# Interleaving the probability and row transposes with the first FFN layer's matmuls on the tensor engine

A Trainium2 kernel in raw Bass, reviewed for correctness before it was run.

## The reference

~~~python
import numpy as np
import jax
import jax.numpy as jnp
def _softmax(x, axis=-1):
    return jax.nn.softmax(x, axis=axis)
def _gelu(x):
    return jax.nn.gelu(x, approximate=True)
def _silu(x):
    return jax.nn.silu(x)
def _sigmoid(x):
    return jax.nn.sigmoid(x)
def _layernorm(x, axis=-1, eps=1e-05):
    m = jnp.mean(x, axis=axis, keepdims=True)
    v = jnp.var(x, axis=axis, keepdims=True)
    return (x - m) / jnp.sqrt(v + eps)
def _scatter_add(tgt, idx, src, axis=0):
    return tgt.at[idx].add(src)
def _segment_sum(src, seg, n):
    return jax.ops.segment_sum(src, seg, n)
kernel_name = 'mk_flamingo_gated_d1_seqx_r4_1e13eb'
def setup_inputs(seed: int=0):
    np.random.seed(seed)
    _w = jnp.asarray
    def _rec_inputs():
        import jax
        import jax.numpy as jnp
        _rk = jax.random.key(seed)
        x = -0.0002928 + 1 * jax.random.normal(jax.random.fold_in(_rk, 1), (2, 1024, 256), jnp.float32)
        _lenS = 1024 - jax.random.randint(jax.random.fold_in(_rk, 7), (2,), 0, max(1, 1024 // 4) + 1, jnp.int32)
        _lenS2 = 77 - jax.random.randint(jax.random.fold_in(_rk, 8), (2,), 0, max(1, 77 // 4) + 1, jnp.int32)
        _ctx_1024P = jax.random.normal(jax.random.fold_in(_rk, 11), (2, 16, 256), jnp.float32)
        _ctx_1024c = jax.random.dirichlet(jax.random.fold_in(_rk, 511), 0.3 * jnp.ones((16,), jnp.float32), (2, 77))
        _ctx_1024t = jnp.einsum('bsk,bkd->bsd', _ctx_1024c, _ctx_1024P)
        _ctx_1024t = _ctx_1024t * jax.lax.rsqrt(jnp.mean(jnp.square(_ctx_1024t)) + 1e-12) * 0.953939
        ctx_1024 = -1.52775e-05 + 0.999936 * (_ctx_1024t + 0.3 * jax.random.normal(jax.random.fold_in(_rk, 611), (2, 77, 256), jnp.float32))
        _g = jax.random.normal(jax.random.fold_in(_rk, 9001), (2, 1), jnp.float32)
        _g = jnp.sign(_g) * jnp.maximum(jnp.abs(_g), 1.0) + (_g == 0) * 1.0
        g_xattn = _g[0]
        g_ffn = _g[1]
        return (x, ctx_1024, g_xattn, g_ffn)
    x, ctx_1024, g_xattn, g_ffn = _rec_inputs()
    def _L0_xattn_setup():
        import jax, jax.numpy as jnp
        import numpy as np
        DIM = 256
        NUM_HEADS = 8
        HEAD_DIM = 64
        INNER = NUM_HEADS * HEAD_DIM
        key = jax.random.key(seed)
        ks = jax.random.split(key, 7)
        B, N, M = (8, 128, 1024)
        x = jax.random.normal(ks[0], (B, N, DIM), dtype=jnp.float32)
        context = jax.random.normal(ks[1], (B, M, DIM), dtype=jnp.float32)
        s_in = 1.0 / np.sqrt(DIM)
        s_inner = 1.0 / np.sqrt(INNER)
        Wq = jax.random.normal(ks[2], (DIM, INNER), dtype=jnp.float32) * s_in
        Wk = jax.random.normal(ks[3], (DIM, INNER), dtype=jnp.float32) * s_in
        Wv = jax.random.normal(ks[4], (DIM, INNER), dtype=jnp.float32) * s_in
        Wo = jax.random.normal(ks[5], (INNER, DIM), dtype=jnp.float32) * s_inner
        bo = jax.random.normal(ks[6], (DIM,), dtype=jnp.float32) * 0.01
        return {'x': x, 'context': context, 'Wq': Wq, 'Wk': Wk, 'Wv': Wv, 'Wo': Wo, 'bo': bo}
    _L0_xattn_all = _L0_xattn_setup()
    _L0_xattn_in = {k: v for k, v in _L0_xattn_all.items() if k in ('Wq', 'Wk', 'Wv', 'Wo', 'bo')}
    del _L0_xattn_all
    def _L0_ffn_setup():
        import jax, jax.numpy as jnp
        import numpy as np
        def fixed_quant(x, width, frac_width):
            scale = jnp.float32(2.0 ** frac_width)
            imax = jnp.float32(2 ** (width - 1) - 1)
            imin = jnp.float32(-2 ** (width - 1))
            return jnp.clip(jnp.round(x * scale), imin, imax) / scale
        IN_F, HID_F, OUT_F = (256, 1024, 256)
        B, S = (4, 512)
        ACT_Q = (8, 4)
        W_Q = (8, 6)
        BIAS_Q = (8, 6)
        def quantized_linear(x, w, b):
            xq = fixed_quant(x, *ACT_Q)
            wq = fixed_quant(w, *W_Q)
            bq = fixed_quant(b, *BIAS_Q)
            return jnp.einsum('bsi,oi->bso', xq, wq) + bq
        def quantized_relu(x):
            return jax.nn.relu(fixed_quant(x, *ACT_Q))
        key = jax.random.key(seed)
        k_x, k_w1, k_b1, k_w2, k_b2 = jax.random.split(key, 5)
        x = jax.random.normal(k_x, (B, S, IN_F), dtype=jnp.float32)
        w1 = jax.random.normal(k_w1, (HID_F, IN_F), dtype=jnp.float32) / np.sqrt(IN_F)
        b1 = jax.random.normal(k_b1, (HID_F,), dtype=jnp.float32) / np.sqrt(IN_F)
        w2 = jax.random.normal(k_w2, (OUT_F, HID_F), dtype=jnp.float32) / np.sqrt(HID_F)
        b2 = jax.random.normal(k_b2, (OUT_F,), dtype=jnp.float32) / np.sqrt(HID_F)
        return {'x': x, 'w1': w1, 'b1': b1, 'w2': w2, 'b2': b2}
    _L0_ffn_all = _L0_ffn_setup()
    _L0_ffn_in = {k: v for k, v in _L0_ffn_all.items() if k in ('w1', 'b1', 'w2', 'b2')}
    del _L0_ffn_all
    return {'x': x, 'ctx_1024': ctx_1024, 'g_xattn': g_xattn, 'g_ffn': g_ffn, 'L0_xattn_Wq': _L0_xattn_in['Wq'], 'L0_xattn_Wk': _L0_xattn_in['Wk'], 'L0_xattn_Wv': _L0_xattn_in['Wv'], 'L0_xattn_Wo': _L0_xattn_in['Wo'], 'L0_xattn_bo': _L0_xattn_in['bo'], 'L0_ffn_w1': _L0_ffn_in['w1'], 'L0_ffn_b1': _L0_ffn_in['b1'], 'L0_ffn_w2': _L0_ffn_in['w2'], 'L0_ffn_b2': _L0_ffn_in['b2']}
def reference(x, ctx_1024, g_xattn, g_ffn, L0_xattn_Wq, L0_xattn_Wk, L0_xattn_Wv, L0_xattn_Wo, L0_xattn_bo, L0_ffn_w1, L0_ffn_b1, L0_ffn_w2, L0_ffn_b2):
    import jax
    import jax.numpy as jnp
    def _L0_xattn_ref(x, context, Wq, Wk, Wv, Wo, bo):
        import jax, jax.numpy as jnp
        import numpy as np
        DIM = 256
        NUM_HEADS = 8
        HEAD_DIM = 64
        INNER = NUM_HEADS * HEAD_DIM
        B, N, _ = x.shape
        M = context.shape[1]
        scale = HEAD_DIM ** (-0.5)
        q = (x @ Wq).reshape(B, N, NUM_HEADS, HEAD_DIM).transpose(0, 2, 1, 3)
        k = (context @ Wk).reshape(B, M, NUM_HEADS, HEAD_DIM).transpose(0, 2, 1, 3)
        v = (context @ Wv).reshape(B, M, NUM_HEADS, HEAD_DIM).transpose(0, 2, 1, 3)
        attn = jax.nn.softmax(jnp.einsum('bhnd,bhmd->bhnm', q, k) * scale, axis=-1)
        out = jnp.einsum('bhnm,bhmd->bhnd', attn, v)
        out = out.transpose(0, 2, 1, 3).reshape(B, N, INNER)
        return out @ Wo + bo
    def _L0_ffn_ref(x, w1, b1, w2, b2):
        import jax, jax.numpy as jnp
        import numpy as np
        def fixed_quant(x, width, frac_width):
            scale = jnp.float32(2.0 ** frac_width)
            imax = jnp.float32(2 ** (width - 1) - 1)
            imin = jnp.float32(-2 ** (width - 1))
            return jnp.clip(jnp.round(x * scale), imin, imax) / scale
        IN_F, HID_F, OUT_F = (256, 1024, 256)
        B, S = (4, 512)
        ACT_Q = (8, 4)
        W_Q = (8, 6)
        BIAS_Q = (8, 6)
        def quantized_linear(x, w, b):
            xq = fixed_quant(x, *ACT_Q)
            wq = fixed_quant(w, *W_Q)
            bq = fixed_quant(b, *BIAS_Q)
            return jnp.einsum('bsi,oi->bso', xq, wq) + bq
        def quantized_relu(x):
            return jax.nn.relu(fixed_quant(x, *ACT_Q))
        h = quantized_linear(x, w1, b1)
        h = quantized_relu(h)
        out = quantized_linear(h, w2, b2)
        return out
    x = x + jnp.tanh(g_xattn[0]) * _L0_xattn_ref(_layernorm(x, axis=-1), ctx_1024, L0_xattn_Wq, L0_xattn_Wk, L0_xattn_Wv, L0_xattn_Wo, L0_xattn_bo)
    x = x + jnp.tanh(g_ffn[0]) * _L0_ffn_ref(_layernorm(x, axis=-1), L0_ffn_w1, L0_ffn_b1, L0_ffn_w2, L0_ffn_b2)
    return x
_drawn_inputs = setup_inputs
def setup_inputs(seed=0):
    import zlib
    import numpy as np
    out = dict(_drawn_inputs(seed))
    spreads = {}
    factors = {'L0_xattn_bo': 4.159}
    for name, (base, spread) in spreads.items():
        noise = np.random.default_rng([zlib.crc32(name.encode()), seed]).standard_normal(out[name].shape)
        drawn = base * np.exp(spread * noise) if base else spread * noise
        out[name] = jnp.asarray(drawn.astype(out[name].dtype))
    for name, factor in factors.items():
        out[name] = (out[name] * factor).astype(out[name].dtype)
    return out
~~~

## The kernel before

This version passed the check below.

Parts that the change does not touch are left out, as marked.

~~~python
from contextlib import ExitStack
import concourse.bass as bass
from concourse import mybir
ALU = mybir.AluOpType
ACT = mybir.ActivationFunctionType
AX = mybir.AxisListType
F32 = mybir.dt.float32
BF16 = mybir.dt.bfloat16
F32R = mybir.dt.float32r
I8 = mybir.dt.int8
P = 128
B, N, D = 2, 1024, 256
M = 77
H, HD = 8, 64
INNER = H * HD
F = 1024
DK = D // P
PAIRS = H // 2
HALF = H // 2 * M
HM = H * M
MP = 2 * M
MW = 80
VW = 2 * MW
HMP = H * MW
MC = HMP // P
FC = F // P
TB = N // P
TILES = B * TB
TP = TILES // 2
SCALE = float(HD) ** -0.5
EPS = 1e-5
AQ, WQ = 16.0, 64.0
EARLY = 4
WARM = (5, 2)
assert M < MW and HMP % P == 0 and VW % 32 == 0
U_PIECES = ((0, 0, 128, 0, 0),
            (1, 0, 32, 0, 128), (1, 32, 32, 1, 0), (1, 64, 64, 1, 32),
# ... lines 38 to 40 left out
PARTS = ((0, 0), (0, 1), (1, 0))
def flamingo_kernel(nc, x, ctx_in, g_xattn, g_ffn, wq, wk, wv, wo, bo, w1, b1, w2, b2, out):
    x_v = x.rearrange("b (p t) d -> p b t d", p=P)
    out_v = out.rearrange("b (p t) d -> p b t d", p=P)
    with ExitStack() as stack:
        def sb(name, shape, dt=F32):
            return stack.enter_context(nc.sbuf_tensor(name, shape, dt))
        def ps(name, shape):
            return stack.enter_context(nc.psum_tensor(name, shape, F32))
        def sem(name):
            return stack.enter_context(nc.semaphore(name))
        x_sb = sb("x_sb", [P, TILES, D])
        ctx_sb = sb("ctx_sb", [M, B, D])
        wq_sb = sb("wq_sb", [P, DK, INNER])
        wk_sb = sb("wk_sb", [P, DK, INNER])
        wv_sb = sb("wv_sb", [P, DK, INNER])
        wo_sb = sb("wo_sb", [P, PAIRS, D])
        w1_sb = sb("w1_sb", [P, FC, D])
        w2_sb = sb("w2_sb", [P, DK, F])
        bo_pad = sb("bo_pad", [P, D])
        g_sb = sb("g_sb", [P, 2])
        b1_sb = sb("b1_sb", [P, FC])
        b2_sb = sb("b2_sb", [1, D])
        ident = sb("ident", [P, P])
        ident_b = sb("ident_b", [P, P], BF16)
        bo_at = sb("bo_at", [P, P])
        first_row = sb("first_row", [P, P], BF16)
        warm = sb("warm", [P, 512], BF16)
        mhalf = sb("mhalf", [P, 2])
        ctxT = sb("ctxT", [P, DK, MP])
        wqT = sb("wqT", [P, PAIRS, D])
        kz = sb("kz", [P, B, PAIRS, MP])
        vz = sb("vz", [P, B, PAIRS, VW])
        a_sb = sb("a_sb", [P, 2, B, DK, HM], F32R)
        u_sb = sb("u_sb", [P, 2, B * MC, D], F32R)
        w1q = sb("w1q", [P, FC, D], I8)
        w2q = sb("w2q", [P, DK, F], I8)
        w1T = sb("w1T", [P, DK, F], BF16)
        w2T = sb("w2T", [P, FC, D], BF16)
        b1q = sb("b1q", [P, FC], I8)
# ... lines 81 to 89 left out
        nb1 = sb("nb1", [P, TILES])
        xn = sb("xn", [P, 2, D])
        xT = sb("xT", [P, 2, 2, DK, P], F32R)
        mx = sb("mx", [P, 2, H])
        probs = sb("probs", [P, 2, HMP])
        den = sb("den", [P, 2, H])
        rden = sb("rden", [P, 2, H])
# ... lines 97 to 103 left out
        yq = sb("yq", [P, 2, D], I8)
        x2T = sb("x2T", [P, TP, DK, 2, P], BF16)
        hid_q = sb("hid_q", [P, 4, 512], I8)
        hid = sb("hid", [P, TP, FC, 2, P], BF16)
        sc_ps = ps("sc_ps", [P, 2, 512])
        tr_ps = ps("tr_ps", [P, 1024])
        h_ps = ps("h_ps", [P, 2, 512])
        of_ps = ps("of_ps", [P, 2, 512])
        pT_ps = tr_ps[:, 0:HMP]
        xT_ps = tr_ps[:, HMP:HMP + D]
        attn_ps = of_ps[:, 0, 0:D]
        yT_ps = of_ps[:, 0, D:D + P // 2]
# ... lines 116 to 122 left out
        def yT_of(T):
            return yT_last[T] if T in yT_last else yT_ps
        def ffn_of(T):
            return ffn_last[T] if T in ffn_last else ffn_ps
        def head_blocks(z, j, q):
            at = q * (z.shape[3] // 2)
            return z[HD * q:HD * q + HD, :, 2 * j:2 * j + 2, at:at + M].rearrange("p b c m -> p c b m")
        def probs_v(T):
            return probs[:, T % 2, :].rearrange("p (h m) -> p h m", m=MW)[:, :, 0:M]
        def pair_bank(j, q):
            return tr_ps[HD * q:HD * q + HD, 512 * j:512 * j + 2 * MP].rearrange("p (c b m) -> p c b m", c=2, b=B)
        a_banks = {(0, 0): sc_ps[:, :, 0:HALF], (0, 1): of_ps[:, :, 0:HALF],
                   (1, 0): h_ps[:, :, 0:HALF], (1, 1): h_ps[:, :, 0:HALF]}
        def a_of(b, c, part):
            return a_sb[:, part, b, c, :].rearrange("p (a m) -> p a m", a=2)
        def u_of(b, n, part):
            return u_sb[:, part, MC * b + 2 * n:MC * b + min(2 * n + 2, MC), :].rearrange("p c n -> p (c n)")
        u_banks = {(0, 0): h_ps[:, 0, :], (0, 1): h_ps[:, 1, :], (0, 2): ffn_ps,
                   (1, 0): h_ps[:, 0, :], (1, 1): h_ps[:, 1, :], (1, 2): h_ps[:, 0, 0:D]}
        x_in = [sem(f"x_in{j}") for j in range(4)]
        ctx_in_sb = sem("ctx_in_sb")
# ... lines 144 to 151 left out
        v_psum, v01_ready, v23_ready = sem("v_psum"), sem("v01_ready"), sem("v23_ready")
        u_psum, u_high, u_ready = sem("u_psum"), sem("u_high"), sem("u_ready")
        tg_ready = sem("tg_ready")
        w1_rounded, w2_rounded, wT_psum, w1T_ready, w2T_ready = (sem(n) for n in (
            "w1_rounded", "w2_rounded", "wT_psum", "w1T_ready", "w2T_ready"))
        b1_step, b1_ready, b2_step, b2_ready = sem("b1_step"), sem("b1_ready"), sem("b2_step"), sem("b2_ready")
        st1_done, mv1_ready, ve1_ready, pow1_done, rstd1_ready = (sem(n) for n in (
            "st1_done", "mv1_ready", "ve1_ready", "pow1_done", "rstd1_ready"))
        xn_ready, xT_psum, xT_high, xT_ready = sem("xn_ready"), sem("xT_psum"), sem("xT_high"), sem("xT_ready")
        scores_ready, max_ready, centered, exp_done = sem("scores_ready"), sem("max_ready"), sem("centered"), sem("exp_done")
        den_ready, rden_ready, probs_ready = sem("den_ready"), sem("rden_ready"), sem("probs_ready")
        pT_psum, pT_high, pT_free, pT_low = sem("pT_psum"), sem("pT_high"), sem("pT_free"), sem("pT_low")
        attn_psum, x1_ready = sem("attn_psum"), sem("x1_ready")
        st2_done, mv2_ready, ve2_ready, rstd2_ready, nb2_ready = (sem(n) for n in (
            "st2_done", "mv2_ready", "ve2_ready", "rstd2_ready", "nb2_ready"))
        yq_ready, yT_psum, x2T_ready = sem("yq_ready"), sem("yT_psum"), sem("x2T_ready")
        hid_psum, hid_rounded, hid_last, hid_ready = sem("hid_psum"), sem("hid_rounded"), sem("hid_last"), sem("hid_ready")
        ffn_psum, result_ready, stored = sem("ffn_psum"), sem("result_ready"), sem("stored")
        block = stack.enter_context(nc.Block())
        def live(T):
            return 0 <= T < TILES
        @block.sync
        def _(sp):
# ... lines 175 to 202 left out
        def _(pool):
            nc.gpsimd.memset(ident[:, :], 0.0).then_inc(zeroed, 1)
            nc.gpsimd.memset(bo_at[:, :], 0.0).then_inc(zeroed, 1)
            nc.gpsimd.memset(first_row[:, :], 0.0).then_inc(zeroed, 1)
            pool.wait_ge(zeroed, 3)
            nc.gpsimd.affine_select(out=ident[:, :], in_=ident[:, :], compare_op=ALU.not_equal, fill=1.0, base=0,
                                    pattern=[[-1, P]], channel_multiplier=1).then_inc(ident_set, 1)
            pool.wait_ge(ident_set, 1)
            nc.gpsimd.tensor_copy(ident_b[:, :], ident[:, :]).then_inc(consts, 1)
            nc.gpsimd.memset(bo_at[0:1, M:M + 1], 1.0).then_inc(consts, 1)
            nc.gpsimd.memset(first_row[0:1, :], 1.0).then_inc(consts, 1)
# ... lines 214 to 227 left out
            def normalise_first(T):
                pool.wait_ge(rstd1_ready, T // 2 + 1)
                if T >= 2:
                    pool.wait_ge(xT_psum, T - 1)
                nc.gpsimd.tensor_scalar(xn[:, T % 2, :], x_sb[:, T, :], rstd1[:, T:T + 1], nb1[:, T:T + 1],
                                        ALU.mult, ALU.add).then_inc(xn_ready, 1)
            def softmax_scale(T):
# ... lines 235 to 254 left out
            def hidden_widen(k):
                p, half = k // 2, k % 2
                for n in range(2):
                    if k == FC * 2 - 1 and n == 1:
                        pool.wait_ge(hid_last, 1)
                    else:
                        pool.wait_ge(hid_rounded, 2 * k + n + 1)
                    c = 4 * half + 2 * n
                    nc.gpsimd.tensor_copy(hid[:, p, c:c + 2, :, :].rearrange("p c i r -> p (c i r)"),
                                          hid_q[:, (2 * k + n) % 4, :]).then_inc(hid_ready, 1)
# ... lines 265 to 283 left out
            for s in range(TILES + 4):
                if live(s - 1):
                    normalise_second(s - 1)
                if s == 0:
# ... lines 288 to 290 left out
                if s < EARLY:
                    probsT_low(s)
                if live(s + 1):
                    softmax_scale(s + 1)
                if s == 2:
# ... lines 296 to 299 left out
                if 0 <= s - 4:
                    hidden_widen(s - 4)
                if live(s + 4):
                    normalise_first(s + 4)
        @block.scalar
        def _(act):
            def xT_copy(T):
                act.wait_ge(xT_psum, T + 1)
                nc.scalar.copy(xT[:, T % 2, 0, :, :].rearrange("p c n -> p (c n)"), xT_ps).then_inc(xT_high, 1)
            def exponentials(T):
                act.wait_ge(centered, T + 1)
                nc.scalar.activation(probs_v(T), probs_v(T), ACT.Exp, scale=SCALE).then_inc(exp_done, 1)
            def a_copy(b, c):
                act.wait_ge(a_psum, DK * b + c + 1)
                nc.scalar.copy(a_of(b, c, 0), a_banks[b, c]).then_inc(a_high, 1)
            def u_copy(b, n):
                act.wait_ge(u_psum, 3 * b + n + 1)
                nc.scalar.copy(u_of(b, n, 0), u_banks[b, n]).then_inc(u_high, 1)
            def pT_copy(T):
                act.wait_ge(pT_psum, T + 1)
                nc.scalar.copy(pT[:, T % 2, 0, :], pT_ps).then_inc(pT_high, 1)
                if T < EARLY:
                    if T > 0:
                        act.wait_ge(pT_low, T)
                    nc.scalar.copy(pT_full[:, :], pT_ps).then_inc(pT_free, 1)
            def hidden_round(k, n):
                p, half = k // 2, k % 2
                act.wait_ge(hid_psum, 2 * k + n + 1)
                if 2 * k + n >= 4:
                    act.wait_ge(hid_ready, 2 * k + n - 3)
                for c in range(2):
                    chunk = 4 * half + 2 * n + c
                    ins = nc.scalar.activation(hid_q[:, (2 * k + n) % 4, D * c:D * c + D], h_ps[:, n, D * c:D * c + D],
                                               ACT.Relu, bias=b1z[:, chunk:chunk + 1])
                ins.then_inc(hid_rounded, 1)
            def rowsT_second(T):
                act.wait_ge(yT_psum, T + 1)
                nc.scalar.copy(x2T[:, T // 2, :, T % 2, :],
                               yT_of(T).bitcast(I8).rearrange("p (r c) -> p c r", c=DK)).then_inc(x2T_ready, 1)
            def round_weights(w_in, w_sb, w_q, done):
                act.wait_ge(w_in, 16)
# ... lines 341 to 344 left out
            def w1T_copy():
                act.wait_ge(wT_psum, 1)
                src = wT_ps.bitcast(I8).rearrange("p (n c) -> p c n", c=DK)
                for c in range(DK):
                    nc.scalar.activation(w1T[:, c, :], src[:, c, :], ACT.Copy, scale=1 / WQ).then_inc(w1T_ready, 1)
            def w2T_copy():
                act.wait_ge(wT_psum, 2)
# ... lines 352 to 355 left out
            act.wait_ge(ctxT_psum, 1)
            nc.scalar.copy(ctxT[:, :, :].rearrange("p c n -> p (c n)"), sc_ps[:, 0, 0:DK * MP]).then_inc(ctxT_ready, 1)
            act.wait_ge(kz_zero, 1)
            act.wait_ge(k_psum, 1)
            for q in range(2):
                nc.scalar.copy(head_blocks(kz, 0, q), pair_bank(0, q)).then_inc(k01_ready, 1)
            for j in range(2):
                act.wait_ge(wqT_psum, j + 1)
                nc.scalar.copy(wqT[:, 2 * j:2 * j + 2, :].rearrange("p c n -> p (c n)"), h_ps[:, j, :]).then_inc(wqT_ready, 1)
            a_copy(0, 0)
            a_copy(0, 1)
            act.wait_ge(xT_psum, 2)
            nc.scalar.copy(xT[:, :, 0, :, :].rearrange("p i c n -> p i (c n)"),
                           h_ps[:, 0, :].rearrange("p (i n) -> p i n", i=2)).then_inc(xT_high, 2)
            act.wait_ge(vz_zero, 1)
            act.wait_ge(v_psum, 1)
# ... lines 372 to 379 left out
            for s in range(TILES):
                if live(s + 1):
                    exponentials(s + 1)
                pT_copy(s)
                if live(s + 3):
                    xT_copy(s + 3)
                if s == 0:
# ... lines 387 to 418 left out
        def _(dve):
# ... lines 420 to 422 left out
            for i in range(2):
                pads = probs[:, i, :].rearrange("p (h m) -> p h m", m=MW)
                nc.vector.memset(pads[:, 1:H, M:MW], 0.0).then_inc(pad_set, 1)
                nc.vector.memset(pads[:, 0, M:M + 1], 1.0).then_inc(pad_set, 1)
                nc.vector.memset(pads[:, 0, M + 1:MW], 0.0).then_inc(pad_set, 1)
            def stats_first(j):
                dve.wait_ge(x_in[min(j, 2) if j < 4 else 3], 16)
                for T in (2 * j, 2 * j + 1):
                    nc.vector.bn_stats(st1[:, T, :], x_sb[:, T, :]).then_inc(st1_done, 1)
                for T in (2 * j, 2 * j + 1):
                    dve.wait_ge(st1_done, T + 1)
                    nc.vector.bn_aggr(mv1[:, T, :], st1[:, T, :]).then_inc(mv1_ready, 1)
            def center(T):
                i = T % 2
                dve.wait_ge(scores_ready, T + 1)
                nc.vector.tensor_reduce(mx[:, i, :].rearrange("p (a h) -> p a h", a=2), sc_v, AX.X,
                                        ALU.max).then_inc(max_ready, 1)
                dve.wait_ge(max_ready, T + 1)
                if T >= 2:
                    dve.wait_ge(pT_psum, T - 1)
                nc.vector.tensor_tensor(probs_v(T).rearrange("p (a h) m -> p a h m", a=2), sc_v,
                                        mx[:, i, :].rearrange("p (a h) -> p a h", a=2).unsqueeze(3)
                                        .to_broadcast([P, 2, H // 2, M]), ALU.subtract).then_inc(centered, 1)
            def denominators(T):
                i = T % 2
                dve.wait_ge(exp_done, T + 1)
                nc.vector.tensor_reduce(den[:, i, :], probs_v(T), AX.X,
                                        ALU.add).then_inc(den_ready, 1)
                dve.wait_ge(den_ready, T + 1)
                nc.vector.reciprocal(rden[:, i, :], den[:, i, :]).then_inc(rden_ready, 1)
            def a_low(b, c):
                dve.wait_ge(a_high, DK * b + c + 1)
                nc.vector.tensor_tensor(a_of(b, c, 1), a_banks[b, c], a_of(b, c, 0).bitcast(F32), ALU.subtract).then_inc(a_ready, 1)
            def u_low(b, n):
                dve.wait_ge(u_high, 3 * b + n + 1)
                nc.vector.tensor_tensor(u_of(b, n, 1), u_banks[b, n], u_of(b, n, 0).bitcast(F32), ALU.subtract).then_inc(u_ready, 1)
            def rowsT_low(T):
                i = T % 2
                dve.wait_ge(xT_high, T + 1)
                nc.vector.tensor_tensor(xT[:, i, 1, :, :].rearrange("p c n -> p (c n)"), xT_ps,
                                        xT[:, i, 0, :, :].rearrange("p c n -> p (c n)").bitcast(F32),
                                        ALU.subtract).then_inc(xT_ready, 1)
            def probsT_low(T):
                dve.wait_ge(pT_high, T + 1)
                if live(T + 3):
                    dve.wait_ge(xT_high, T + 4)
                nc.vector.tensor_tensor(pT[:, T % 2, 1, :], pT_ps, pT[:, T % 2, 0, :].bitcast(F32),
                                        ALU.subtract).then_inc(pT_low, 1)
            def residual(T):
                dve.wait_ge(attn_psum, T + 1)
                nc.vector.scalar_tensor_tensor(out=x_sb[:, T, :], in0=attn_ps, scalar=tg[:, 0:1], in1=x_sb[:, T, :],
                                               op0=ALU.mult, op1=ALU.add).then_inc(x1_ready, 1)
            def stats_second(T):
                dve.wait_ge(x1_ready, T + 1)
                nc.vector.bn_stats(st2[:, T % 2, :], x_sb[:, T, :]).then_inc(st2_done, 1)
                dve.wait_ge(st2_done, T + 1)
                nc.vector.bn_aggr(mv2[:, T % 2, :], st2[:, T % 2, :]).then_inc(mv2_ready, 1)
            def result(T):
                dve.wait_ge(ffn_psum, T + 1)
                nc.vector.scalar_tensor_tensor(out=x_sb[:, T, :], in0=ffn_of(T), scalar=tg[:, 1:2], in1=x_sb[:, T, :],
                                               op0=ALU.mult, op1=ALU.add).then_inc(result_ready, 1)
            stats_first(0)
            dve.wait_ge(k_psum, 2)
            dve.wait_ge(kz_zero, 1)
            for q in range(2):
                nc.vector.tensor_copy(head_blocks(kz, 1, q), pair_bank(1, q)).then_inc(k23_ready, 1)
            a_low(0, 0)
            stats_first(1)
            a_low(0, 1)
            dve.wait_ge(xT_high, 2)
            nc.vector.tensor_tensor(xT[:, :, 1, :, :].rearrange("p i c n -> p i (c n)"),
                                    h_ps[:, 0, :].rearrange("p (i n) -> p i n", i=2),
                                    xT[:, :, 0, :, :].rearrange("p i c n -> p i (c n)").bitcast(F32),
                                    ALU.subtract).then_inc(xT_ready, 2)
            dve.wait_ge(v_psum, 2)
            dve.wait_ge(vz_zero, 1)
            for q in range(2):
                nc.vector.tensor_copy(head_blocks(vz, 1, q), pair_bank(1, q)).then_inc(v23_ready, 1)
            stats_first(2)
            center(0)
            denominators(0)
            for n in range(3):
                u_low(0, n)
            rowsT_low(2)
            center(1)
            dve.wait_ge(tg_ready, 1)
            for s in range(TILES):
                if live(s - 1):
                    residual(s - 1)
                    stats_second(s - 1)
                if live(s + 1):
                    denominators(s + 1)
                if s == 0:
                    stats_first(3)
                if s == 1:
                    stats_first(4)
                if s in (3, 4, 5):
                    stats_first(s + 2)
                if s >= EARLY:
                    probsT_low(s)
                if live(s + 3):
                    rowsT_low(s + 3)
                if s in (0, 1):
                    a_low(1, s)
                if s == 2:
                    u_low(1, 0)
                    u_low(1, 1)
                if s == 3:
                    u_low(1, 2)
                if live(s - 6):
                    result(s - 6)
                if live(s + 2):
                    center(s + 2)
            residual(TILES - 1)
            stats_second(TILES - 1)
            for T in range(TILES - 6, TILES - 2):
                result(T)
            last = FC - 1
            dve.wait_ge(hid_psum, 4 * TP)
            dve.wait_ge(hid_ready, 4 * TP - 4)
            for c in range(2):
                chunk = FC - 2 + c
                ins = nc.vector.tensor_scalar(hid_q[:, 3, D * c:D * c + D], h_ps[:, 1, D * c:D * c + D],
                                              b1z[:, chunk:chunk + 1], 0.0, ALU.add, ALU.max)
            ins.then_inc(hid_last, 1)
            for T in range(TILES - 2, TILES):
                result(T)
        @block.tensor
        def _(pe):
            def warm_up(times):
                for _ in range(times):
                    nc.tensor.matmul(of_ps[:, 1, :], warm[:, 0:P], warm[:, :], start=True, stop=True)
            def keysT(w, done, pairs):
                for j in pairs:
                    at = 512 * (j // 2) + MP * (j % 2)
                    for c in range(DK):
                        ins = nc.tensor.matmul(tr_ps[:, at:at + MP], w[:, c, P * j:P * j + P], ctxT[:, c, :],
                                               start=(c == 0), stop=(c == DK - 1))
                ins.then_inc(done, 1)
            def score_weights(b, c):
                for j in range(PAIRS):
                    at = MP * (j % 2)
                    ins = nc.tensor.matmul(a_banks[b, c][:, j // 2, at:at + MP], wqT[:, j, P * c:P * c + P], kz[:, b, j, :],
                                           start=True, stop=True)
                    if (b, c, j) == (0, 0, 1):
                        pe.wait_ge(wqT_ready, 2)
                        pe.wait_ge(k23_ready, 2)
                ins.then_inc(a_psum, 1)
            def output_weights(b, n):
                for c, row, rows, j, col in U_PIECES:
                    if c // 2 != n:
                        continue
                    dst = u_banks[b, n][:, D * (c % 2):D * (c % 2) + D]
                    ins = nc.tensor.matmul(dst[row:row + rows, :], vz[:, b, j, col:col + rows], wo_sb[:, j, :],
                                           start=True, stop=(c > 0), tile_position=(0, row))
                    if c == 0:
                        ins = nc.tensor.matmul(dst, bo_at[:, :], bo_pad[:, :], start=False, stop=True)
                ins.then_inc(u_psum, 1)
            def probsT_read(T):
                if T < EARLY:
                    pe.wait_ge(pT_free, T + 1)
                else:
                    pe.wait_ge(pT_low, T + 1)
            def rowsT(T):
                pe.wait_ge(xn_ready, T + 1)
                pe.wait_ge(xT_ready, T)
                if T >= 4:
                    probsT_read(T - 4)
                for c in range(DK):
                    ins = nc.tensor.transpose(xT_ps[:, P * c:P * c + P], xn[:, T % 2, P * c:P * c + P], ident[:, :])
                ins.then_inc(xT_psum, 1)
            def scores(T):
                pe.wait_ge(xT_high, T + 1)
                if T >= 1:
                    pe.wait_ge(centered, T)
                if T == TB:
                    pe.wait_ge(a_ready, 2 * DK)
                for p, q in PARTS:
                    if p == 1:
                        pe.wait_ge(xT_ready, T + 1)
                    for c in range(DK):
                        for a in range(2):
                            first, last = (c, p, q) == (0, *PARTS[0]), (c, p, q) == (DK - 1, *PARTS[-1])
                            ins = nc.tensor.matmul(sc_ps[:, a, 0:HALF], xT[:, T % 2, p, c, :],
                                                   a_sb[:, q, T // TB, c, HALF * a:HALF * a + HALF], start=first, stop=last)
                ins.then_inc(scores_ready, 1)
            def probsT(T):
                pe.wait_ge(probs_ready, T + 1)
                if T > 0:
                    probsT_read(T - 1)
                else:
                    pe.wait_ge(pad_set, 6)
                pe.wait_ge(xT_ready, min(T + 3, TILES))
                for c in range(MC):
                    ins = nc.tensor.transpose(pT_ps[:, P * c:P * c + P], probs[:, T % 2, P * c:P * c + P], ident[:, :])
                ins.then_inc(pT_psum, 1)
            def attend(T):
                pe.wait_ge(pT_high, T + 1)
                if T > 0:
                    pe.wait_ge(x1_ready, T)
                if T > 1:
                    pe.wait_ge(x2T_ready, T - 1)
                if T % TB == 0:
                    pe.wait_ge(u_ready, 3 * (T // TB + 1))
                for p, q in PARTS:
                    if p == 1:
                        pe.wait_ge(pT_low, T + 1)
                    for c in range(MC):
                        first, last = (c, p, q) == (0, *PARTS[0]), (c, p, q) == (MC - 1, *PARTS[-1])
                        ins = nc.tensor.matmul(attn_ps, pT[:, T % 2, p, P * c:P * c + P], u_sb[:, q, MC * (T // TB) + c, :],
                                               start=first, stop=last)
                ins.then_inc(attn_psum, 1)
            def quantisedT(T):
                pe.wait_ge(yq_ready, T + 1)
                pe.wait_ge(x1_ready, min(T + 2, TILES))
                ins = nc.tensor.transpose(yT_of(T).bitcast(BF16), yq[:, T % 2, :].bitcast(BF16), ident_b[:, :])
                ins.then_inc(yT_psum, 1)
            def hidden(k):
                p, half = k // 2, k % 2
                pe.wait_ge(x2T_ready, 2 * p + 2)
                if k == 0:
                    pe.wait_ge(w1T_ready, 2)
                    pe.wait_ge(u_ready, 6)
                for n in range(2):
                    if k > 0:
                        pe.wait_ge(hid_rounded, 2 * k + n - 1)
                    for c in range(2):
                        chunk = 4 * half + 2 * n + c
                        for d in range(DK):
                            ins = nc.tensor.matmul(h_ps[:, n, D * c:D * c + D], w1T[:, d, P * chunk:P * chunk + P],
                                                   x2T[:, p, d, :, :].rearrange("p i r -> p (i r)"),
                                                   start=(d == 0), stop=(d == DK - 1))
                    ins.then_inc(hid_psum, 1)
            def ffn_half(T, half):
                p, i = T // 2, T % 2
                pe.wait_ge(hid_ready, 4 * p + 2 * half + 2)
                for c in range(4 * half, 4 * half + 4):
                    nc.tensor.matmul(ffn_of(T), hid[:, p, c, i, :], w2T[:, c, :], start=(c == 0), stop=False)
            def ffn_bias(T):
                nc.tensor.matmul(ffn_of(T), first_row[:, :], b2_row[:, :], start=False, stop=True).then_inc(ffn_psum, 1)
            def ffn_out(T):
                if T == 0:
                    pe.wait_ge(w2T_ready, 2)
                    pe.wait_ge(b2_ready, 1)
                    pe.wait_ge(consts, 6)
                elif T not in ffn_last:
                    pe.wait_ge(result_ready, T)
                ffn_half(T, 0)
                ffn_half(T, 1)
                ffn_bias(T)
            def weights1T():
                pe.wait_ge(w1_rounded, 2)
                pe.wait_ge(u_ready, 3)
                pe.wait_ge(consts, 1)
                for n in range(FC):
                    ins = nc.tensor.transpose(wT_ps.bitcast(BF16)[:, P * n:P * n + P], w1q[:, n, :].bitcast(BF16), ident_b[:, :])
                ins.then_inc(wT_psum, 1)
            def weights2T():
                pe.wait_ge(w2_rounded, 2)
                pe.wait_ge(w1T_ready, 2)
                for q in range(4):
                    for o in range(DK):
                        n = DK * q + o
                        ins = nc.tensor.transpose(wT_ps.bitcast(BF16)[:, P * n:P * n + P],
                                                  w2q[:, o, D * q:D * q + D].bitcast(BF16), ident_b[:, :])
                ins.then_inc(wT_psum, 1)
            pe.wait_ge(warm_set, 1)
            warm_up(WARM[0])
            pe.wait_ge(ident_set, 1)
            pe.wait_ge(ctx_in_sb, 16)
            for c in range(DK):
                for b in range(B):
                    ins = nc.tensor.transpose(sc_ps[:, 0, MP * c + M * b:MP * c + M * b + M],
                                              ctx_sb[:, b, P * c:P * c + P], ident[0:M, 0:M])
            ins.then_inc(ctxT_psum, 1)
            warm_up(WARM[1])
            pe.wait_ge(wk_in, 16)
            pe.wait_ge(ctxT_ready, 1)
            keysT(wk_sb, k_psum, (0, 1))
            keysT(wk_sb, k_psum, (2, 3))
            pe.wait_ge(wq_in, 16)
            for j in range(PAIRS):
                for c in range(DK):
                    ins = nc.tensor.transpose(h_ps[:, j // 2, D * (j % 2) + P * c:D * (j % 2) + P * c + P],
                                              wq_sb[:, c, P * j:P * j + P], ident[:, :])
                if j % 2:
                    ins.then_inc(wqT_psum, 1)
            pe.wait_ge(wqT_ready, 1)
            pe.wait_ge(k01_ready, 2)
            score_weights(0, 0)
            score_weights(0, 1)
            pe.wait_ge(wv_in, 16)
            keysT(wv_sb, v_psum, (0, 1))
            for T in range(2):
                pe.wait_ge(xn_ready, T + 1)
                for c in range(DK):
                    ins = nc.tensor.transpose(h_ps[:, 0, D * T + P * c:D * T + P * c + P], xn[:, T, P * c:P * c + P], ident[:, :])
                ins.then_inc(xT_psum, 1)
            keysT(wv_sb, v_psum, (2, 3))
            pe.wait_ge(a_ready, 2)
            scores(0)
            pe.wait_ge(wo_in, 16)
            pe.wait_ge(v01_ready, 2)
            pe.wait_ge(bo_in, 16)
            output_weights(0, 0)
            pe.wait_ge(v23_ready, 2)
            output_weights(0, 1)
            output_weights(0, 2)
            rowsT(2)
            scores(1)
            for s in range(TILES):
                if live(s + 3):
                    rowsT(s + 3)
                if s == 0:
                    pe.wait_ge(u_ready, 2)
                    score_weights(1, 0)
                probsT(s)
                if s == 1:
                    pe.wait_ge(a_ready, 3)
                    score_weights(1, 1)
                    weights1T()
                if s == 2:
                    pe.wait_ge(a_ready, 4)
                    output_weights(1, 0)
                    output_weights(1, 1)
                if s == 3:
                    pe.wait_ge(u_ready, 4)
                    output_weights(1, 2)
                    weights2T()
                if s >= 4:
                    hidden(s - 4)
                if s >= 2:
                    quantisedT(s - 2)
                if s >= 6:
                    ffn_out(s - 6)
                if live(s + 2):
                    scores(s + 2)
                attend(s)
            hidden(TILES - 4)
            quantisedT(TILES - 2)
            ffn_out(TILES - 6)
            hidden(TILES - 3)
            pe.wait_ge(x1_ready, TILES)
            ffn_out(TILES - 5)
            quantisedT(TILES - 1)
            hidden(TILES - 2)
            ffn_out(TILES - 4)
            hidden(TILES - 1)
            ffn_out(TILES - 3)
            pe.wait_ge(x2T_ready, TILES)
            for half in range(2):
                for T in (TILES - 2, TILES - 1):
                    ffn_half(T, half)
                    if half == 1:
                        ffn_bias(T)
_INS = ['x', 'ctx_1024', 'g_xattn', 'g_ffn', 'L0_xattn_Wq', 'L0_xattn_Wk', 'L0_xattn_Wv', 'L0_xattn_Wo', 'L0_xattn_bo',
        'L0_ffn_w1', 'L0_ffn_b1', 'L0_ffn_w2', 'L0_ffn_b2']
_OUTS = [((2, 1024, 256), 'float32')]
def kernel(**inputs):
    import numpy as _np
    import concourse.bacc as _bacc
    from concourse import mybir as _mybir
    from concourse.bass_utils import run_bass_kernel_spmd as _run
    nc = _bacc.Bacc("TRN2", target_bir_lowering=False, num_devices=1)
    arrays, args = {}, []
    for name in _INS:
        a = _np.ascontiguousarray(inputs[name])
        arrays[f"in_{name}_dram"] = a
        args.append(nc.dram_tensor(f"in_{name}_dram", a.shape, _mybir.dt.from_np(a.dtype), kind="ExternalInput").ap())
    for i, (shape, dtype) in enumerate(_OUTS):
        dt = _mybir.dt.from_np(_np.dtype(dtype))
        args.append(nc.dram_tensor(f"out_{i}_dram", shape, dt, kind="ExternalOutput").ap())
    flamingo_kernel(nc, *args)
    r = _run(nc, [arrays], core_ids=[0])
    got = tuple(r.results[0][f"out_{i}_dram"] for i in range(len(_OUTS)))
    return got[0]
~~~

## The change

From trip 4 of the main loop on, the tensor engine no longer issues the five probability transposes, the two row transposes and the eight hidden-layer matmuls as separate runs. The new `hidden_between_transposes(k, T)` puts one transpose in front of each hidden matmul: first the chunks of `probsT(T)`, then those of `rowsT(T + 3)`. The waits are split out into `probsT_wait` and `rowsT_wait` so that each group keeps its conditions and semaphore increments. The aim is to mix transposes with dense bf16 matmuls and let the softmax path's PSUM copy start while the hidden layer is still running.

~~~diff
--- before.py
+++ after.py
@@ -582,16 +582,19 @@
                 if T < EARLY:
                     pe.wait_ge(pT_free, T + 1)
                 else:
                     pe.wait_ge(pT_low, T + 1)
-            def rowsT(T):
+            def rowsT_wait(T):
                 pe.wait_ge(xn_ready, T + 1)
                 pe.wait_ge(xT_ready, T)
                 if T >= 4:
                     probsT_read(T - 4)
-                for c in range(DK):
-                    ins = nc.tensor.transpose(xT_ps[:, P * c:P * c + P], xn[:, T % 2, P * c:P * c + P], ident[:, :])
-                ins.then_inc(xT_psum, 1)
+            def rowsT_chunk(T, c):
+                return nc.tensor.transpose(xT_ps[:, P * c:P * c + P], xn[:, T % 2, P * c:P * c + P], ident[:, :])
+            def rowsT(T):
+                rowsT_wait(T)
+                rowsT_chunk(T, 0)
+                rowsT_chunk(T, 1).then_inc(xT_psum, 1)
             def scores(T):
                 pe.wait_ge(xT_high, T + 1)
                 if T >= 1:
                     pe.wait_ge(centered, T)
@@ -605,18 +608,22 @@
                             first, last = (c, p, q) == (0, *PARTS[0]), (c, p, q) == (DK - 1, *PARTS[-1])
                             ins = nc.tensor.matmul(sc_ps[:, a, 0:HALF], xT[:, T % 2, p, c, :],
                                                    a_sb[:, q, T // TB, c, HALF * a:HALF * a + HALF], start=first, stop=last)
                 ins.then_inc(scores_ready, 1)
-            def probsT(T):
+            def probsT_wait(T):
                 pe.wait_ge(probs_ready, T + 1)
                 if T > 0:
                     probsT_read(T - 1)
                 else:
                     pe.wait_ge(pad_set, 6)
                 pe.wait_ge(xT_ready, min(T + 3, TILES))
-                for c in range(MC):
-                    ins = nc.tensor.transpose(pT_ps[:, P * c:P * c + P], probs[:, T % 2, P * c:P * c + P], ident[:, :])
-                ins.then_inc(pT_psum, 1)
+            def probsT_chunk(T, c):
+                return nc.tensor.transpose(pT_ps[:, P * c:P * c + P], probs[:, T % 2, P * c:P * c + P], ident[:, :])
+            def probsT(T):
+                probsT_wait(T)
+                for c in range(MC - 1):
+                    probsT_chunk(T, c)
+                probsT_chunk(T, MC - 1).then_inc(pT_psum, 1)
             def attend(T):
                 pe.wait_ge(pT_high, T + 1)
                 if T > 0:
                     pe.wait_ge(x1_ready, T)
@@ -648,8 +655,36 @@
                         pe.wait_ge(hid_rounded, 2 * k + n - 1)
                     for c in range(2):
                         chunk = 4 * half + 2 * n + c
                         for d in range(DK):
+                            ins = nc.tensor.matmul(h_ps[:, n, D * c:D * c + D], w1T[:, d, P * chunk:P * chunk + P],
+                                                   x2T[:, p, d, :, :].rearrange("p i r -> p (i r)"),
+                                                   start=(d == 0), stop=(d == DK - 1))
+                    ins.then_inc(hid_psum, 1)
+            def hidden_between_transposes(k, T):
+                p, half = k // 2, k % 2
+                probsT_wait(T)
+                pe.wait_ge(x2T_ready, 2 * p + 2)
+                if k == 0:
+                    pe.wait_ge(w1T_ready, 2)
+                    pe.wait_ge(u_ready, 6)
+                for n in range(2):
+                    if k > 0:
+                        pe.wait_ge(hid_rounded, 2 * k + n - 1)
+                    for c in range(2):
+                        chunk = 4 * half + 2 * n + c
+                        for d in range(DK):
+                            m = 4 * n + 2 * c + d
+                            if m < MC:
+                                ins = probsT_chunk(T, m)
+                                if m == MC - 1:
+                                    ins.then_inc(pT_psum, 1)
+                            elif m < MC + DK and live(T + 3):
+                                if m == MC:
+                                    rowsT_wait(T + 3)
+                                ins = rowsT_chunk(T + 3, m - MC)
+                                if m == MC + 1:
+                                    ins.then_inc(xT_psum, 1)
                             ins = nc.tensor.matmul(h_ps[:, n, D * c:D * c + D], w1T[:, d, P * chunk:P * chunk + P],
                                                    x2T[:, p, d, :, :].rearrange("p i r -> p (i r)"),
                                                    start=(d == 0), stop=(d == DK - 1))
                     ins.then_inc(hid_psum, 1)
@@ -730,14 +765,15 @@
             output_weights(0, 2)
             rowsT(2)
             scores(1)
             for s in range(TILES):
-                if live(s + 3):
+                if live(s + 3) and s < 4:
                     rowsT(s + 3)
                 if s == 0:
                     pe.wait_ge(u_ready, 2)
                     score_weights(1, 0)
-                probsT(s)
+                if s < 4:
+                    probsT(s)
                 if s == 1:
                     pe.wait_ge(a_ready, 3)
                     score_weights(1, 1)
                     weights1T()
@@ -749,9 +785,9 @@
                     pe.wait_ge(u_ready, 4)
                     output_weights(1, 2)
                     weights2T()
                 if s >= 4:
-                    hidden(s - 4)
+                    hidden_between_transposes(s - 4, s)
                 if s >= 2:
                     quantisedT(s - 2)
                 if s >= 6:
                     ffn_out(s - 6)
~~~

## The check

The check is the build for the chip, then a run in the instruction-level simulator with its race detector on. The run must end, and the outputs must be finite and agree with the reference within bounds. The ways it can end:

A. it passes
B. a data race: two accesses to the same memory (SBUF, PSUM or DRAM) that nothing orders, a PSUM bank conflict among them
C. a semaphore race: a wait that different increments can meet, or an increment or clear that is not ordered with a wait and can change what the wait sees
D. deadlock or hang: instructions wait on each other for ever, whether the build finds the cycle, the simulator stops, or the run times out
E. NaN or inf turns up in an output or on the way
F. wrong values: finite, but they differ from the reference by more than the check allows
G. a read of memory that was never written or still holds another tile's data, or an access out of bounds
H. the build refuses the kernel: no space, an operand or instruction that the hardware rules do not allow, or a check of the builder such as low-precision accumulation
I. the chip stops the program with an error

## The review, before the run

**What moves.** For s >= 4 the tensor engine used to run `rowsT(s+3)`, `probsT(s)`, `hidden(s-4)`. It now runs `probsT_wait(s)`, then eight slots m = 4n + 2c + d. With MC = 640/128 = 5, m = 0..4 are probability chunks, m = 5, 6 are row chunks and m = 7 has none. The relative order of the two transposes is therefore reversed.

**Counts.** `pT_psum` rises once per trip at m = 4. `xT_psum` rises once at m = 6 for s = 4..12, giving rows 7..15, and `rowsT(3..6)` come from trips 0..3. `hid_psum` still rises twice per k. These totals are unchanged.

**Deadlock.** The hidden-layer waits now stand in front of `pT_psum`, so their producers must not sit behind `pT_copy(s)` on ScalarE.
- `hid_rounded` up to 2k needs the rounds of hidden s-5. Pool runs `hidden_widen(s-5)` before `normalise_first(s+3)`. The old `rowsT(s+3)` preceded `probsT(s)`, so those rounds already had to come before `pT_copy(s)`.
- `x2T_ready` of at most s-2 is covered, because `attend(s-1)` already waited for that value.
- `w1T_ready` 2 is required by `weights2T` in trip 3.
- `u_ready` 6 comes from VectorE trip 3, before `center(5)`, on which `exponentials(5)` depends.
- `rowsT_wait(s+3)` needs `xn_ready` s+4 and `xT_ready` s+3, both produced by work of trip s-1.

No cycle is found.

**h_ps.** Bank n is rewritten after `hid_rounded >= 2k + n - 1`, which is the previous k's round of that same bank. The interleaved transposes write `tr_ps`, so the start/stop groups in `h_ps` are undisturbed.

**SBUF.** `probs`, `xn`, `xT` and `pT` keep their old guards. Indices, shapes and dtypes are the same as before.

**tr_ps: the least trusted place.** `tr_ps` is [P, 1024] fp32, two 2 KiB banks.
- `pT_ps` is columns 0:640, so its last 128 columns (512:640) lie in bank 1.
- `xT_ps` is columns 640:896, also in bank 1.

The Trainium skill's PSUM page says a TensorE write and a ScalarE read of one bank and quadrant collide even at disjoint columns. The kernel plainly guards by bank: `probsT` waits for `xT_ready` of the earlier rows, and `probsT_low` waits for `xT_high` T+4.

In the old order, `rowsT(s+3)` finished before `probsT(s)` raised `pT_psum`. The copy `nc.scalar.copy(pT[:, T % 2, 0, :], pT_ps)` could not overlap it.

In the new order, `pT_psum` reaches s+1 at m = 4, which releases that ScalarE copy. The tensor engine then does one 256-column matmul and issues `rowsT_chunk(T + 3, 0)` and later chunk 1 into bank 1.

`rowsT_wait(s+3)` asks for `xn_ready` s+4, `xT_ready` s+3 and `probsT_read(s-1)`. The last is `pT_free` 4 at s = 4, and `pT_low` s afterwards. The last two of the three concern earlier reads; none says that `pT_copy(s)` has finished. The intervening `hid_rounded` wait at n = 1 comes before m = 4 and also concerns the previous k.

At s = 4, ScalarE reads `tr_ps[:, 0:640]` after `pT_psum` >= 5, while the tensor engine writes `tr_ps[:, 640:896]` for row 7. Nothing orders the two. By the skill's ScalarE cycle formula the copy lasts about (172 + 640)/1.2, some 680 ns. One 256-column matmul is near 110 ns when warm, so real overlap is likely too. The pattern repeats through s = 12.

VectorE is safe: `probsT_low(s)` waits for `xT_high` s+4, which follows the row writes. `xT_copy(s+3)` is behind `pT_copy(s)` on ScalarE and waits for `xT_psum`. Making row chunk 0 wait for `pT_high` s+1 would restore the order.

**Numerics.** The arithmetic is unchanged. The two accesses touch different columns, so wrong values would not be the first sign.

Chances: A 7%, B 86%, C 1%, D 3%, E 0.5%, F 1%, G 0.5%, H 0.5%, I 0.5%.

Forecast: B

## The result

The version failed with a data race.

~~~text
PsumBankConflict: PSUM bank conflict (core 0): Activation READ(tr_ps) and the earlier PE WRITE(tr_ps) both use PSUM bank 3, partitions 0-31, and nothing orders them: the earlier instruction is PE instruction #270 and engine Activation is only synchronized with PE instructions through #266. Two engines may not access one 2048-byte PSUM bank within the same 32-partition quadrant at the same time, reads included and whether or not their bytes overlap (here partitions 0-127 on PE and 0-127 on Activation): the bank is one single-ported RAM per partition and the hardware does not arbitrate. On trn2 the NEFF runs to completion and NRT reports TRAINIUM_NC_ERROR_TYPE_PSUM_COLLISION (NRT_EXEC_COMPLETED_WITH_ERR, code 1004), a colliding read can return corrupted data and a colliding Activation or DVE write is mostly dropped; measured for every pairing of a PE write, an Activation read or write and a DVE read or write in one block, clean across quadrants and across banks. Order the two with a semaphore wait, or put them on different banks. (neuron-cc's scheduler fences such pairs, in a pass concourse does not run; Tile serializes the accesses to each PSUM bank.)
Prior Instruction I-1566 :  PE Matmult out=[dt.float32@tr_ps_set+768:[[1024, 128], [1, 128]]] in=[dt.float32@ident_set:[[128, 128], [1, 128]], dt.float32@xn_set+384:[[512, 128], [1, 128]]] start_tensor_calc=True stop_tensor_calc=True is_transpose=True tile_size=(128, 128) tile_position=(0, 0)  update:S[xT_psum]++1
Current Instruction I-556 : ACT TensorCopy wait:S[pT_psum]>=5 out=[dt.float32r@pT_set:[[2560, 128], [1, 640]]] in=[dt.float32@tr_ps_set:[[1024, 128], [1, 640]]]  update:S[pT_high]++1
~~~

## The repair

A later version passed the same check. Against the failing version:

~~~diff
--- before.py
+++ after.py
@@ -656,40 +656,41 @@
                     for c in range(2):
                         chunk = 4 * half + 2 * n + c
                         for d in range(DK):
                             ins = nc.tensor.matmul(h_ps[:, n, D * c:D * c + D], w1T[:, d, P * chunk:P * chunk + P],
                                                    x2T[:, p, d, :, :].rearrange("p i r -> p (i r)"),
                                                    start=(d == 0), stop=(d == DK - 1))
                     ins.then_inc(hid_psum, 1)
             def hidden_between_transposes(k, T):
                 p, half = k // 2, k % 2
-                probsT_wait(T)
                 pe.wait_ge(x2T_ready, 2 * p + 2)
                 if k == 0:
                     pe.wait_ge(w1T_ready, 2)
                     pe.wait_ge(u_ready, 6)
                 for n in range(2):
                     if k > 0:
                         pe.wait_ge(hid_rounded, 2 * k + n - 1)
                     for c in range(2):
                         chunk = 4 * half + 2 * n + c
                         for d in range(DK):
                             m = 4 * n + 2 * c + d
-                            if m < MC:
-                                ins = probsT_chunk(T, m)
-                                if m == MC - 1:
+                            if m < DK and live(T + 3):
+                                if m == 0:
+                                    rowsT_wait(T + 3)
+                                ins = rowsT_chunk(T + 3, m)
+                                if m == DK - 1:
+                                    ins.then_inc(xT_psum, 1)
+                            elif DK <= m < DK + MC:
+                                if m == DK:
+                                    probsT_wait(T)
+                                ins = probsT_chunk(T, m - DK)
+                                if m == DK + MC - 1:
                                     ins.then_inc(pT_psum, 1)
-                            elif m < MC + DK and live(T + 3):
-                                if m == MC:
-                                    rowsT_wait(T + 3)
-                                ins = rowsT_chunk(T + 3, m - MC)
-                                if m == MC + 1:
-                                    ins.then_inc(xT_psum, 1)
                             ins = nc.tensor.matmul(h_ps[:, n, D * c:D * c + D], w1T[:, d, P * chunk:P * chunk + P],
                                                    x2T[:, p, d, :, :].rearrange("p i r -> p (i r)"),
                                                    start=(d == 0), stop=(d == DK - 1))
                     ins.then_inc(hid_psum, 1)
             def ffn_half(T, half):
                 p, i = T // 2, T % 2
                 pe.wait_ge(hid_ready, 4 * p + 2 * half + 2)
                 for c in range(4 * half, 4 * half + 4):
                     nc.tensor.matmul(ffn_of(T), hid[:, p, c, i, :], w2T[:, c, :], start=(c == 0), stop=False)
~~~

## Which parts matter

Each of these was run through the same check:

- only the part of the repair at lines 665 to 665 (from `probsT_wait(T)`) of the failing version: failed with a data race ("RaceCondition: Single-core race (core 0) / READ(probs) without proper synchronization with prior op WRITE(probs) which is Pool instruction #67, but this READ is only synchronized with Pool instructions through #66. / Prior Instruction I-210 :  PL TensorTensor wait:S[rden_ready]>=5 out=[dt.float32@probs_set:[[1280, 128], [80, 8], [1, 77]]] in=[dt.float32@probs_set:[[1280, 128], [80, 8], [1, 77]], dt.float32@rden_set:[[16, 128], [1, 8], [0, 77]]] op=AluOpType.mult  update:S[probs_ready]++1")
- only the part of the repair at lines 677 to 686 (from `if m < MC:`) of the failing version: passed the check

## Why

**The fault.** `hidden_between_transposes` reversed the two groups of transposes. It issues the five probability chunks at m = 0..4 and raises `pT_psum` at `if m == MC - 1`. Only then, at m = 5 and 6, does it issue `rowsT_chunk(T + 3, m - MC)`.

Both groups write `tr_ps`, [P, 1024] fp32, which is two 2 KiB banks of 512 columns. `pT_ps` is columns 0:640 and `xT_ps` is columns 640:896. Columns 512:640 and 640:896 lie in the same second bank, which the message calls PSUM bank 3.

**The order of events.** Before the change, `rowsT(s + 3)` came ahead of `probsT(s)`. `pT_psum` was therefore raised after both row transposes, and a ScalarE copy that waited for it was ordered behind them.

After the change, the increment at m = 4 releases `nc.scalar.copy(pT[:, T % 2, 0, :], pT_ps)` while two writes to that bank are still to come. `rowsT_wait(T + 3)` asks for `xn_ready`, an earlier `xT_ready` and `probsT_read(T - 1)`. None of these says that `pT_copy(T)` has finished.

**The message, counted out.**
- Trips 0 to 3 raise `pT_psum` to 4 and trip 4 raises it to 5. `wait:S[pT_psum]>=5` is therefore `pT_copy(4)`.
- The write at `tr_ps_set+768` is 640 + 128, row chunk 1. Its input `xn_set+384` is 256 + 128, which is slot 1 and fits row tile 7 = 4 + 3.
- If PE #266 is probability chunk 4, then #267 is the hidden matmul at m = 4, #268 row chunk 0, #269 the next matmul and #270 row chunk 1. This agrees with "only synchronized with PE instructions through #266".

Row chunk 0 is equally unordered. The message names chunk 1 only, and does not say why.

**The repair.** The new branch at lines 677 to 686 puts the row chunks at m = 0, 1 and the probability chunks at m = 2..6. `pT_psum` is then raised after `xT_psum`, so `pT_copy` is again ordered behind both row writes. That part alone passed the check. It is a real cure: a semaphore now covers the write, instead of the two accesses merely being moved apart in time.

The new order opens no opposite conflict. `xT_copy(s + 3)` is released by `xT_psum` while probability chunks still write the bank, but on ScalarE it stands behind `pT_copy(s)`, which waits for the last of them. `rowsT_low` and `probsT_low` on VectorE wait for `xT_high`.

**What does not matter.** Removing `probsT_wait(T)` at line 665 has nothing to do with the cure. Removed alone, it leaves the probability transposes with no wait on `probs_ready`, and that run stopped on a race over `probs` against Pool's `softmax_scale`, whose wait `rden_ready>=5` is tile 4.

In the full repair the wait reappears at `if m == DK`, in front of the first reader. With lines 677 to 686 alone it runs twice, which is harmless. Moving it takes the wait for `probs_ready` out from in front of the row transposes and the first two hidden matmuls. While row transposes remain (s <= 12) they still wait for `xn_ready` s + 4, and Pool issues `normalise_first(s + 3)` after `softmax_scale(s)`, so little is freed there; no run shows a gain in time.

**Not settled.** The message shows a missing order. It does not show that the two accesses overlapped in time.

## On a chip

It can do harm. The Trainium skill's PSUM page says that a TensorE write and a ScalarE read in one bank and quadrant at once raise `PSUM_COLLISION`, status 1004, even at disjoint columns, and that the colliding read mostly returns wrong data. Whether the two overlap on a given run depends on timing that nothing above shows, since ScalarE also runs `exponentials(s + 1)` ahead of `pT_copy(s)`.

## The review in hindsight

The review was right in letter, place and trip. The deciding step was to turn column ranges into banks ("its last 128 columns (512:640) lie in bank 1") and then ask which PE instructions the increment at m = 4 no longer covers. Going through `rowsT_wait` condition by condition closed the case: "none says that `pT_copy(s)` has finished". Its instance, s = 4 with row 7, is the one that the message names.

One statement went further than the code allows. "real overlap is likely too" assumes that ScalarE is idle and waiting when `pT_psum` rises. The ScalarE loop runs `exponentials(s + 1)` before `pT_copy(s)`, so the copy may start later than the increment. The forecast did not depend on this, because the check needs only a missing order.

The proposed repair, a wait for `pT_high` s + 1 before row chunk 0, would also order the pair, but would hold the tensor engine until the ScalarE copy ends; not run. Restoring the old order of the groups, as the shown repair does, needs no new wait.

## What to carry to other kernels

When two groups of instructions on one engine swap places, list what each semaphore increment used to cover simply by coming later in program order. A write that moves from before an increment to after it loses that order, even if every wait and every total count is kept. For PSUM, do this by 2 KiB bank and 32-partition quadrant and not by column range: a view that runs past column 512 of an fp32 tensor can share a bank with its neighbour. When a wait is moved, check that it still stands in front of the first access, read or write, that it protects.
